# A change to a kernel

A Trainium2 kernel in raw Bass. Each change is traced through the code before it is run; then its result is given, and at the end why.

## The inputs

From the reference program:

~~~python
kernel_name = 'mk_lm_tower_d2_tok_ids256_r4_e459e1'
~~~

The reference program's inputs, by name, type and shape:

~~~text
x: int32 [8, 1024]
L0_tok_emb_table: float32 [256, 64]
L0_tok_W1: float32 [64, 128]
L0_tok_b1: float32 [64]
L0_tok_W2: float32 [64, 64]
L0_tok_b2: float32 [64]
L0_tok_gamma: float32 [64]
L0_tok_beta: float32 [64]
L0_attn_wq: float32 [512, 65]
L0_attn_wv: float32 [512, 65]
L0_attn_wk: float32 [8, 64]
L0_attn_fanout_w: float32 [64, 65]
L0_attn_a2a: int32 [255]
L0_ffn_W_gat: float32 [64, 16]
L0_ffn_att_src: float32 [4, 4]
L0_ffn_att_dst: float32 [4, 4]
L0_ffn_b_gat: float32 [16]
L0_ffn_ln_gamma: float32 [16]
L0_ffn_ln_beta: float32 [16]
L0_ffn_W1: float32 [4, 64, 128]
L0_ffn_b1: float32 [4, 128]
L0_ffn_W2: float32 [4, 128, 64]
L0_ffn_b2: float32 [4, 64]
L0_ffn_edge_index: int32 [2, 262144]
L1_attn_Wq: float32 [64, 64]
L1_attn_Wk: float32 [64, 64]
L1_attn_Wv: float32 [64, 64]
L1_ffn_router_w: float32 [8, 64]
L1_ffn_w1: float32 [8, 64, 64]
L1_ffn_b1: float32 [8, 64]
L1_ffn_w2: float32 [8, 64, 64]
L1_ffn_b2: float32 [8, 64]
~~~

## The kernel

This version passes the check below. Parts that the changes do not touch are left out, as marked.

~~~python
import concourse.bass as bass
from concourse import mybir
from concourse.alu_op_type import AluOpType as ALU
from contextlib import ExitStack
F32 = mybir.dt.float32
BF16 = mybir.dt.bfloat16
I32 = mybir.dt.int32
U8 = mybir.dt.uint8
F16 = mybir.dt.float16
ACT = mybir.ActivationFunctionType
AX = mybir.AxisListType
P = 128
BATCH, SEQ, D = 8, 1024, 64
NODES = BATCH * SEQ
TILES = NODES // P
EDGES = 262144
COLS = EDGES // P
KEY_BASE = 0x30000000
GH, GE = 4, 4
GF = GH * GE
ROW = GF + GH
OUT = ROW + GH
LOW = 1e30
ROUND = 1.5 * 2 ** 23
DROPPED = 1 << 20
class Stage(ExitStack):
    def __init__(self, nc, c):
        super().__init__()
        self.nc = nc
        c.stages += 1
        self.tag = f"s{c.stages}_"
        self.used, self.whole = c.used, c.whole
    def sb(self, name, shape, dt=F32):
        return self.enter_context(self.nc.sbuf_tensor(self.tag + name, shape, dt))
    def ps(self, name, shape, dt=F32):
        return self.enter_context(self.nc.psum_tensor(self.tag + name, shape, dt))
    def sem(self, name):
        s = self.enter_context(self.nc.semaphore(self.tag + name))
        self.used.append(s)
        return s
    def pool_sem(self, name):
        return self.whole.enter_context(self.nc.semaphore(self.tag + name))
# ... lines 43 to 45 left out
        def _(sp):
            for s in c.used:
                sp.sem_clear(s)
            c.used.clear()
class Done:
    def __init__(self, sem, base=0):
        self.sem, self.base, self.n = sem, base, 0
    def add(self, instruction, by=1):
        instruction.then_inc(self.sem, by)
        self.n += by
        return self.base + self.n
    def wait(self, engine):
        engine.wait_ge(self.sem, self.base + self.n)
# ... lines 59 to 76 left out
        def _(dve):
            dve.wait_ge(const_step, 2)
            nc.vector.tensor_copy(c.ident_b[:, :], c.ident[:, :])
            nc.vector.tensor_copy(c.upper_b[:, :], c.upper[:, :])
            nc.vector.tensor_copy(c.iota_b[:, :], c.iota_i[:, :])
            nc.vector.tensor_copy(c.part_f[:, :], c.part_i[:, :])
# ... lines 83 to 89 left out
class Norm:
    def __init__(self, nc, ctx, name, T, n):
        self.nc, self.T, self.n = nc, T, n
        self.mean = ctx.sb(name + "_mean", [P, T])
        self.var = ctx.sb(name + "_var", [P, T])
        self.std = ctx.sb(name + "_std", [P, T])
        self.inv = ctx.sb(name + "_inv", [P, T])
        self.var_ready = ctx.sem(name + "_var_ready")
        self.std_ready = ctx.sem(name + "_std_ready")
# ... lines 99 to 119 left out
def token_tables(nc, c, w, tab_h, tab_x, tab_xt):
    with Stage(nc, c) as ctx:
        sb = ctx.sb
        sem = ctx.sem
# ... lines 124 to 130 left out
        loaded, hid_done, act_done, out_done, x_done, xt_done, step = map(
            sem, ("loaded", "hid_done", "act_done", "out_done", "x_done", "xt_done", "step"))
        n1, n2 = Norm(nc, ctx, "n1", 2, D), Norm(nc, ctx, "n2", 2, D)
        with nc.Block() as block:
            @block.sync
            def _(sp):
                load_all(sp, [(emb_t[:, :], w["emb_t"]), (w1_t[:, :], w["tok_w1_t"]), (b1[:, :], w["tok_b1"]),
                              (w2_t[:, :], w["tok_w2_t"]), (gamma[:, :], on_every_partition(w["tok_gamma"], D)),
                              (beta[:, :], on_every_partition(w["tok_beta"], D))], loaded)
# ... lines 140 to 152 left out
            def _(act):
                act.wait_ge(loaded, 16 * 6)
                act.wait_ge(hid_done, 1)
                nc.scalar.activation(hid[0:D, :], hid_ps[:, :], ACT.Relu, bias=b1[:, 0:1]).then_inc(act_done, 1)
                n1.root(act)
                n2.root(act)
            @block.vector
            def _(dve):
# ... lines 161 to 175 left out
                nc.vector.tensor_tensor(tab_x[:, :, :], centred[:, :, :], n2.wide(n2.inv), ALU.mult).then_inc(x_done, 1)
                dve.wait_ge(xt_done, 1)
                nc.vector.tensor_copy(tab_xt[0:D, :], xt_ps[:, :])
class WordTiles:
    HALF, BLOCKS, PAIRS = 64, VOCAB // 64, HEADS0 // 2
    UNITS = BLOCKS * PAIRS * HALF
    AHEAD = 8
    def __init__(self, nc, s):
        sb = s.sb
# ... lines 185 to 191 left out
        self.gap = sb("gap", [P, self.AHEAD, VOCAB])
        self.dist = sb("dist", [P, self.BLOCKS * self.PAIRS, VOCAB])
# ... lines 194 to 207 left out
        pair, block = row // 4, row % 4
# ... lines 209 to 220 left out
def word_projections(nc, c, w, tab_xt, t):
    HALF, BLOCKS, PAIRS = t.HALF, t.BLOCKS, t.PAIRS
    with Stage(nc, c) as ctx:
        sb, ps, sem = ctx.sb, ctx.ps, ctx.sem
# ... lines 225 to 229 left out
        loaded, consts, picked, q_done, q_read, k_done, v_done, v_read, keys_ready, step = map(
            sem, ("loaded", "consts", "picked", "q_done", "q_read", "k_done", "v_done", "v_read", "keys_ready", "step"))
        with nc.Block() as block:
            @block.sync
            def _(sp):
                load_all(sp, [(wq_t[:, :, :, :], w["wq_t"].rearrange("i (a h o) -> i a h o", a=PAIRS, h=2)),
                              (wv_t[:, :, :, :], w["wv_t"].rearrange("i (a h o) -> i a h o", a=PAIRS, h=2)),
                              (wk[:, :], w["wk_pairs"]), (t.fan_t[:, :], w["fan_t"]),
                              (t.fan_b[:, :], w["fan_t"][D:D + 1, :].to_broadcast([P, D]))], loaded)
            @block.gpsimd
            def _(pool):
                nc.gpsimd.memset(t.pick[:, :], 0.0)
                nc.gpsimd.iota(block_word_i[:, :], [[HALF, BLOCKS]], base=0, channel_multiplier=1).then_inc(consts, 1)
# ... lines 243 to 267 left out
            def _(dve):
# ... lines 269 to 287 left out
                for b in range(BLOCKS):
                    dve.wait_ge(v_done, b + 1)
                    nc.vector.tensor_copy(t.value[:, b], v_ps[:, :, :]).then_inc(v_read, 1)
                dve.wait_ge(keys_ready, 1)
                dve.wait_ge(k_done, 2)
                nc.vector.tensor_scalar_mul(t.key_sum[:, :], k_ps[:, 0:PAIRS * BLOCKS], -1.0 / D ** 0.5)
            @block.scalar
# ... lines 295 to 301 stand in the diff
        e = sb("e", [P, 2, BLOCKS, PAIRS, VOCAB])
# ... lines 303 to 311 stand in the diff
        turn_ps = [ps(f"turn_ps{j}", [D, 4, P]) for j in range(2)]
        cleared, e_ready, counted, weighed_ready, den_done, num_done, num_read, gate_in, gate_out, turn_in, turned, turn_out, step = map(
            sem, ("cleared", "e_ready", "counted", "weighed_ready", "den_done", "num_done", "num_read", "gate_in", "gate_out", "turn_in",
                  "turned", "turn_out", "step"))
        with nc.Block() as block:
            @block.gpsimd
# ... lines 318 to 323 stand in the diff
                    r = slice(h * HALF, (h + 1) * HALF)
                    nc.scalar.activation(e[r, h].rearrange("p b a v -> p (b a) v"), t.dist[r, :, :], ACT.Exp).then_inc(e_ready, 1)
                act.wait_ge(gate_in, 1)
                nc.scalar.activation(gate[:, :, :, :], total[:, :, :, :], ACT.Exp, scale=-1.702).then_inc(gate_out, 1)
            @block.tensor
            def _(pe):
                pe.wait_ge(cleared, 2)
                pe.wait_ge(e_ready, 2)
                pe.wait_ge(counted, 1)
# ... lines 333 to 359 left out
                pe.wait_ge(turn_out, 2 * BATCH // 4)
# ... lines 361 to 366 left out
            def _(dve):
                done = Done(step)
                v = nc.vector
                for b in range(BLOCKS):
                    for s in range(BATCH):
                        done.wait(dve)
                        done.add(v.scalar_tensor_tensor(
                            match[:, :], words[:, s * SEQ:(s + 1) * SEQ], t.block_word[:, b:b + 1], chosen[:, :],
                            ALU.is_equal, ALU.mult, accum_out=count[:, b, s:s + 1]))
                done.wait(dve)
                dve.sem_inc(counted, 1)
                for b in range(BLOCKS):
                    for a in range(PAIRS):
                        last = v.tensor_tensor(weighed[:, b, a], count[:, b].unsqueeze(2).to_broadcast([P, BATCH, D]),
# ... lines 381 to 386 stand in the diff
                done.wait(dve)
                done.add(v.reciprocal(inv[:, :, :, :], inv[:, :, :, :]))
                done.wait(dve)
                n = 0
                for dh in range(2):
                    for head in range(HEADS0):
                        dve.wait_ge(num_done, n + 1)
                        v.tensor_tensor(part[:, n % 2], num_ps[n % 2][:, :, :], inv[:, dh, head].unsqueeze(2).to_broadcast([P, BATCH, D]),
                                        ALU.mult).then_inc(num_read, 1)
# ... lines 396 to 401 stand in the diff
                dve.wait_ge(gate_out, 1)
                done.add(v.tensor_scalar_add(gate[:, :, :, :], gate[:, :, :, :], 1.0))
                done.wait(dve)
                done.add(v.reciprocal(gate[:, :, :, :], gate[:, :, :, :]))
                done.wait(dve)
                v.tensor_tensor(gate[:, :, :, :], gate[:, :, :, :], total[:, :, :, :], ALU.mult).then_inc(turn_in, 1)
                for n in range(2 * BATCH // 4):
                    dve.wait_ge(turned, n + 1)
                    v.tensor_copy(mixed_t[0:D, n // 2, (n % 2) * 4:(n % 2) * 4 + 4], turn_ps[n % 2][:, :, :]).then_inc(turn_out, 1)
                done.add(v.tensor_tensor(base[:, :, :], tab_h[:, :, :], tab_x[:, :, :], ALU.add))
# ... lines 412 to 420 left out
GC = 16
COL_GROUPS = COLS // GC
NAME_UNITS = 2
def name_edges(nc, c, w, codes, lo_row, hi_row, wt):
    NH = NODES // P
    KEYS_A = 255
    with Stage(nc, c) as ctx:
        sb = ctx.sb
# ... lines 429 to 441 left out
        chosen = turns.sb("chosen", [P, SEQ // P])
        turn_ps = [turns.ps(f"turn_ps{j}", [P, COLS // 2], BF16) for j in range(4)]
        tok_ps, chosen_ps = turns.ps("tok_ps", [P, NH]), turns.ps("chosen_ps", [P, SEQ // P])
        loaded, src_in, made, step, codes_ready, tok_ready, names_ready, turned, turned_sb, tok_turned, counted, sent = (
            ctx.sem(s) for s in ("loaded", "src_in", "made", "step", "codes_ready", "tok_ready", "names_ready", "turned", "turned_sb",
                                 "tok_turned", "counted", "sent"))
        with turns, nc.Block() as block:
            @block.gpsimd
            def _(pool):
                nc.gpsimd.iota(place_i[:, :], [[1, SEQ]], base=0, channel_multiplier=0)
                nc.gpsimd.memset(named_i[:, :], -1).then_inc(made, 1)
# ... lines 453 to 465 left out
            def _(pe):
# ... lines 467 to 479 left out
                last.then_inc(counted, 1)
            @block.scalar
            def _(act):
                for n, tile in enumerate((lo_t, hi_t)):
                    for j in range(2):
                        act.wait_ge(turned, 2 * n + j + 1)
                        nc.scalar.copy(tile[:, j * COLS // 2:(j + 1) * COLS // 2], turn_ps[2 * n + j][:, :]).then_inc(turned_sb, 1)
            @block.vector
            def _(dve):
# ... lines 489 to 517 left out
                dve.wait_ge(counted, 1)
# ... lines 519 to 535 left out
        kept = sb("kept", [P, 2, GC * P // 2], F16)
# ... lines 537 to 542 left out
        with nc.Block() as block:
            @block.sync
            def _(sp):
                lo_rows = lo_row.rearrange("(g n) -> g n", n=GC * P)
                hi_rows = hi_row.rearrange("(g s n) -> g s n", s=2, n=GC * P // 2)
                for g in range(COL_GROUPS):
                    if g >= 4:
                        sp.wait_ge(hot_ready, g - 3)
                    sp.dma_start(lo[:, g % 4], lo_rows[g:g + 1, :].to_broadcast([P, GC * P])).then_inc(lo_in[g % 4], 16)
                    if g >= 4:
                        sp.wait_ge(kept_ready, g - 3)
                    for s in range(2):
                        sp.dma_start(hi[s * NH:(s + 1) * NH, g % 4], hi_rows[g, s:s + 1, :].to_broadcast([NH, GC * P // 2])).then_inc(hi_in[g % 4], 16)
            @block.vector
            def _(dve):
                v = nc.vector
                def compare(g):
# ... lines 560 to 562 left out
                    v.tensor_scalar(hot[:, g % 2], lo[:, g % 4], c.part_f[:, 0:1], None, ALU.is_equal).then_inc(hot_ready, 1)
                def keep(g):
# ... lines 565 to 568 left out
                    v.scalar_tensor_tensor(kept[:, g % 2], hi[:, g % 4], half_p[:, 0:1], row_ps[g % 2][:, :],
                                           ALU.is_equal, ALU.mult).then_inc(kept_ready, 1)
# ... lines 571 to 603 left out
            def _(act):
                for band in range(COL_GROUPS // BAND):
                    wt.make_gaps(act, band * BAND * NAME_UNITS, (band + 1) * BAND * NAME_UNITS)
                    act.wait_ge(told, (band + 1) * BAND)
                    nc.scalar.copy(codes[:, band * BAND * GC:(band + 1) * BAND * GC],
                                   code_ps[band % 2][:, :, :, :].rearrange("p g s j -> p (g s j)")).then_inc(read, 1)
def sort_edges(nc, c, edge_index, codes, sorted_keys, wt):
# ... lines 611 to 613 left out
    with Stage(nc, c) as ctx:
        sb = ctx.sb
        dst, kind = sb("dst", [P, COLS], I32), sb("kind", [P, COLS], I32)
# ... lines 617 to 626 left out
        loaded, step, flipped, turned, evacuated, crossed = (
            ctx.sem(s) for s in ("loaded", "step", "flipped", "turned", "evacuated", "crossed"))
        with nc.Block() as block:
            @block.sync
            def _(sp):
                sp.dma_start(dst[:, :], edge_index[1].rearrange("(p c) -> p c", p=P)).then_inc(loaded, 16)
            @block.vector
            def _(dve):
# ... lines 635 to 676 left out
                for k in range(PHASES, LAST + 1):
                    if k > PHASES:
# ... lines 679 to 692 left out
                        dve.sem_inc(crossed, 1)
# ... lines 694 to 709 left out
            def _(pe):
# ... lines 711 to 727 left out
                wt.sum_gaps(pe, shares[-2], shares[-1])
            @block.scalar
            def _(act):
                for k in range(LAST - PHASES):
                    for i, tile in enumerate((rows[0], cols[0])):
                        wt.make_gaps(act, shares[2 * k + i], shares[2 * k + i + 1])
                        for n, q in enumerate(range(4)):
                            act.wait_ge(turned, 8 * k + 4 * i + n + 1)
                            nc.scalar.copy(tile[:, q * 4 * P:(q + 1) * 4 * P].rearrange("p (i n) -> p i n", i=4),
                                           turn_ps[q][:, :, :]).then_inc(evacuated, 1)
                wt.make_gaps(act, shares[-2], shares[-1])
# ... lines 739 to 781 stand in the diff
                sp.dma_start(earlier[1:P, :, :], part[0:P - 1, :, :]).then_inc(shifted, 16)
                sp.wait_ge(filled, 1)
# ... lines 784 to 792 stand in the diff
            def _(pe):
                pe.wait_ge(below_ready, 1)
                for t in range(TILES):
                    for k in range(2):
                        nc.tensor.matmul(lead_ps[t // 16][:, t % 16], below[:, t], change[:, k], start=(k == 0), stop=(k == 1))
                    last = nc.tensor.matmul(which_ps[:, t:t + 1], below[:, t], ones_b[:, :], start=True, stop=True)
                last.then_inc(matched, 1)
                nc.tensor.matmul(total_ps[:, :], c.ones[:, :], valid[:, :], start=True, stop=True).then_inc(matched, 1)
            @block.vector
            def _(dve):
# ... lines 803 to 810 left out
                v.tensor_copy(dst[:, :], dst_i[:, :]).then_inc(dst_ready, 1)
# ... lines 812 to 815 left out
                v.tensor_copy(part[:, :, :], part_i[:, :, :]).then_inc(part_ready, 1)
                dve.wait_ge(dst_ready, 1)
# ... lines 818 to 827 left out
                dve.wait_ge(part_ready, 1)
                dve.wait_ge(shifted, 32)
                done.add(v.tensor_tensor(change[:, :, :], part[:, :, :], earlier[:, :, :], ALU.subtract))
                done.wait(dve)
                dve.sem_inc(below_ready, 1)
                done.add(v.tensor_tensor(not_first[:, 1:COLS], dst[:, 1:COLS], dst[:, 0:COLS - 1], ALU.is_equal))
                done.add(v.tensor_tensor(not_first[:, 0:1], dst[:, 0:1], previous[:, :], ALU.is_equal))
                done.wait(dve)
                done.add(v.tensor_scalar(minus_low[:, :], not_first[:, :], -1.0, LOW, ALU.add, ALU.mult))
                done.add(v.tensor_reduce(has_none[:, :], not_first[:, :], AX.X, ALU.min))
                dve.wait_ge(matched, 1)
                for j in range(TILES // 16):
                    tiles = slice(16 * j, 16 * j + 16)
                    done.add(v.tensor_tensor(less[:, tiles], lead_ps[j][:, :, :], mine[:, tiles].unsqueeze(2).to_broadcast([P, 16, BLOCKS]),
                                             ALU.is_lt))
                done.wait(dve)
# ... lines 844 to 876 stand in the diff
        words_i = sb("words_i", [P, NODES], I32)
        named_i, named = sb("named_i", [P, 2], I32), sb("named", [P, 2])
        place_i, place = sb("place_i", [P, SEQ], I32), sb("place", [P, SEQ])
        names = sb("names", [P, 2, SEQ], BF16)
        ones_b = sb("ones_b", [P, P], BF16)
        count_ps = ctx.ps("named_ps", [P, 2, SEQ // 2])
        loaded, made, named_loaded, names_ready, counted, step = (
            ctx.sem(n) for n in ("loaded", "made", "named_loaded", "names_ready", "counted", "step"))
        with nc.Block() as block:
            @block.gpsimd
            def _(pool):
                nc.gpsimd.iota(place_i[:, :], [[1, SEQ]], base=0, channel_multiplier=0)
                nc.gpsimd.memset(named_i[:, :], -1).then_inc(made, 1)
            @block.sync
            def _(sp):
                sp.dma_start(words_i[:, :], on_every_partition(w["tokens"], NODES)).then_inc(loaded, 16)
                sp.wait_ge(made, 1)
                with nc.allow_non_contiguous_dma(reason="255 words"):
                    sp.dma_start(named_i[:, 0:1], w["a2a"][0:P].rearrange("(p o) -> p o", o=1)).then_inc(named_loaded, 16)
                    sp.dma_start(named_i[0:KEYS - P, 1:2], w["a2a"][P:KEYS].rearrange("(p o) -> p o", o=1)).then_inc(named_loaded, 16)
            @block.vector
            def _(dve):
# ... lines 899 to 907 left out
                dve.wait_ge(counted, 1)
# ... lines 909 to 912 left out
            def _(pe):
                pe.wait_ge(names_ready, 1)
                for q in range(2):
                    for j in range(2):
                        last = nc.tensor.matmul(count_ps[:, q], ones_b[:, :], names[:, j, q * (SEQ // 2):(q + 1) * (SEQ // 2)],
                                                start=(j == 0), stop=(j == 1))
                last.then_inc(counted, 1)
def look_up(nc, c, words, chosen, chosen_table, plain_table, node_t):
    HALF = SEQ // 2
    with Stage(nc, c) as ctx:
        sb = ctx.sb
# ... lines 924 to 927 left out
        step, hot_ready, hot_used, copied = (
            ctx.sem(n) for n in ("step", "hot_ready", "hot_used", "copied"))
# ... lines 930 to 968 left out
            def _(act):
                for s in range(BATCH):
                    for half in range(2):
                        act.wait_ge(hot_used, 2 * s + half + 1)
                        nc.scalar.copy(node_t[:, s * SEQ + half * HALF:s * SEQ + (half + 1) * HALF], node_ps[half][:, :]).then_inc(copied, 1)
def to_nodes(nc, c, node_t, h, add):
    T4 = 4
    with Stage(nc, c) as ctx:
# ... lines 977 to 980 left out
        with nc.Block() as block:
            @block.scalar
            def _(act):
                act.sem_inc(turned, 2)
                with act.Fori(0, TILES // T4 // 2) as i:
                    for half in range(2):
                        act.wait_ge(turned, 2 * i + (half + 1))
                        nc.scalar.copy(stage[:, half], by_tile[:, bass.ds(i * (2 * T4) + half * T4, T4)]).then_inc(staged, 1)
            @block.tensor
            def _(pe):
                with pe.Fori(0, TILES // T4 // 2) as i:
                    for half in range(2):
                        pe.wait_ge(staged, 2 * i + (half + 1))
                        pe.wait_ge(read, 2 * i + (half + 1))
                        pe.sem_inc(go, 1)
# ... lines 996 to 999 left out
            def _(dve):
                dve.sem_inc(read, 2)
# ... lines 1002 to 1011 left out
def norm_project(nc, c, h, x_t, weight, proj, add_back=False):
    with Stage(nc, c) as ctx:
        sb = ctx.sb
# ... lines 1015 to 1020 left out
        loaded, step, staged, turned, added, staged_t, copied, projected, read, go = (
            ctx.sem(s) for s in
            ("loaded", "step", "staged", "turned", "added", "staged_t", "copied", "projected", "read", "go"))
        norm = Norm(nc, ctx, "norm", TILES, D)
        LOOPS = TILES // T4 // 4
        with nc.Block() as block:
            @block.sync
            def _(sp):
                if n:
                    sp.dma_start(w_sb[:, :], weight).then_inc(loaded, 16)
            @block.vector
            def _(dve):
                done = Done(step)
                norm.centre(dve, done, h[:, :, :], centred[:, :, :], square[:, :, :])
                dve.sem_inc(turned, 2)
                dve.sem_inc(added, 2)
                def normalise(i, u):
# ... lines 1038 to 1041 left out
                    nc.vector.tensor_tensor(stage[:, u % 2], centred[:, tiles],
                                            norm.inv[:, tiles].unsqueeze(2).to_broadcast([P, T4, D]), ALU.mult).then_inc(staged, 1)
# ... lines 1044 to 1046 left out
                def keep(i, u):
                    dve.wait_ge(projected, 4 * i + (u + 1))
                    nc.vector.tensor_copy(proj[:, bass.ds(i * (4 * T4) + u * T4, T4)], proj_ps[u % 2][:, :, :]).then_inc(read, 1)
# ... lines 1050 to 1056 left out
            def _(pe):
                def turn(i, u):
                    pe.wait_ge(staged, 4 * i + (u + 1))
                    pe.wait_ge(copied, 4 * i + (u + 1))
                    pe.sem_inc(go, 1)
# ... lines 1062 to 1093 left out
        sb = ctx.sb
# ... lines 1095 to 1107 left out
            def _(sp):
                load_all(sp, [(w1_sb[0:D, :, :], w1), (b1_sb[:, :], b1), (w2_sb[:, :, :], w2),
                              (b2_sb[:, :, :], b2.rearrange("(o e) d -> o e d", o=1).to_broadcast([P, E, D]))], loaded)
# ... lines 1111 to 1140 left out
            def _(act):
                act.wait_ge(loaded, 16 * 4)
                with act.Fori(0, LOOPS) as i:
                    for half in range(2):
                        for e in range(4):
                            act.wait_ge(hid_done, i * 8 + (half * 4 + e + 1))
                            nc.scalar.activation(hid[:, half, e], hid_ps[e][:, :, :], ACT.Gelu, bias=b1_sb[:, e:e + 1]).then_inc(hid_read, 1)
# ... lines 1148 to 1184 left out
def top_two(nc, dve, done, score, gates, rank, top, exp_in, exp_out, act_ask, act_told, asked):
    E = score.shape[2]
    for e in range(E):
        mine = score[:, :, e:e + 1]
# ... lines 1189 to 1213 left out
        sb = ctx.sb
        att = sb("att", [P, 2, GF])
        own, heads, tmp = sb("own", [P, TILES, GH]), sb("heads", [P, TILES, GH]), sb("tmp", [P, 2, TILES, GF])
        loaded, step, ready = (ctx.sem(s) for s in ("loaded", "step", "ready"))
# ... lines 1218 to 1220 left out
            def _(sp):
                load_all(sp, [(att[:, 0], on_every_partition(w["att_src"], GF)), (att[:, 1], on_every_partition(w["att_dst"], GF))], loaded)
# ... lines 1223 to 1236 left out
            def _(pool):
                pool.wait_ge(ready, 2)
                for t in range(TILES):
                    nc.gpsimd.indirect_dma_start(start_rows, bass.IndirectOffsetOnAxis(ap=start_i[:, t:t + 1], axis=0),
                                                 heads[:, t], None, bounds_check=EDGES - 1, oob_is_err=False).then_inc(sent, 16)
                pool.wait_ge(sent, 16 * TILES)
def spread_heads(nc, c, start_rows, not_first, has_none, dst_term):
    with Stage(nc, c) as ctx:
        sb = ctx.sb
# ... lines 1246 to 1251 left out
        loaded, step, pair_ready, turned, carried, back = (
            ctx.sem(s) for s in ("loaded", "step", "pair_ready", "turned", "carried", "back"))
        with nc.Block() as block:
            @block.sync
            def _(sp):
                sp.dma_start(rows[:, :, :], start_rows.rearrange("(p c) f -> p c f", p=P)).then_inc(loaded, 16)
# ... lines 1258 to 1280 left out
            def _(pe):
                pe.wait_ge(pair_ready, 1)
                for k in range(2):
                    last = nc.tensor.transpose(turn_ps[:, k], pair[:, k], c.ident[:, :])
                last.then_inc(turned, 1)
                pe.wait_ge(carried, 1)
                nc.tensor.transpose(back_ps[:, :], carry[:, 0:P], c.ident[0:GH, 0:GH]).then_inc(back, 1)
# ... lines 1288 to 1290 left out
        sb = ctx.sb
# ... lines 1292 to 1296 left out
        loaded, step, normed, turned, copied, projected = (
            ctx.sem(s) for s in ("loaded", "step", "normed", "turned", "copied", "projected"))
# ... lines 1299 to 1301 left out
            def _(sp):
                sp.dma_start(gat_w[:, :], w["gat_w"]).then_inc(loaded, 16)
# ... lines 1304 to 1336 left out
            def _(act):
                norm.root(act)
                act.wait_ge(turned, 1)
                for j in range(5):
                    m = min(4, N - 4 * j)
                    nc.scalar.copy(x_t[:, j * 4 * P:(j * 4 + m) * P].rearrange("d (a p) -> d a p", p=P), turn_ps[j][:, 0:m]).then_inc(copied, 1)
def lay_codes(nc, c, sorted_keys, code_row, masks):
    with Stage(nc, c) as ctx:
        sb = ctx.sb
# ... lines 1346 to 1349 left out
        step, ready, turned, copied, sent = (ctx.sem(s) for s in ("step", "ready", "turned", "copied", "sent"))
# ... lines 1351 to 1365 left out
            def _(pe):
                pe.wait_ge(ready, 1)
                for j in range(4):
                    for i in range(4):
                        last = nc.tensor.transpose(turn_ps[j][:, i], code[:, (4 * j + i) * P:(4 * j + i + 1) * P], c.ident[:, :])
                    last.then_inc(turned, 1)
            @block.scalar
            def _(act):
                for j in range(4):
                    act.wait_ge(turned, j + 1)
                    nc.scalar.copy(code_t[:, j * 4 * P:(j + 1) * 4 * P].rearrange("l (a p) -> l a p", p=P), turn_ps[j][:, :, :]).then_inc(copied, 1)
            @block.sync
            def _(sp):
                sp.wait_ge(copied, 4)
                sp.dma_start(code_row.rearrange("(a l p) -> l a p", l=P, p=P), code_t[:, :].rearrange("l (a p) -> l a p", p=P)).then_inc(sent, 16)
                sp.wait_ge(sent, 16)
EB = 128
# ... lines 1383 to 1385 left out
def aggregate(nc, c, w, code_row, masks, table, not_first, minus_low, dst_term, slot_rows, last_rows):
    with Stage(nc, c) as ctx:
        sb = ctx.sb
# ... lines 1389 to 1392 left out
        got = sb("got", [P, 2, EB, GF])
# ... lines 1394 to 1403 left out
        loaded, hot_ready, looked_up, slots_taken, taken, multiplied, step, ask, told, rows_ready, setup = (
            ctx.sem(s) for s in
            ("loaded", "hot_ready", "looked_up", "slots_taken", "taken", "multiplied", "step", "ask", "told", "rows_ready", "setup"))
        with nc.Block() as block:
            @block.sync
            def _(sp):
                sp.dma_start(att[:, :], on_every_partition(w["att_src"], GF)).then_inc(loaded, 16)
                groups = code_row.rearrange("(g n) -> g n", n=GC * P)
                for g in range(COL_GROUPS):
                    if g >= 4:
                        sp.wait_ge(hot_ready, GROUPS * (g - 3))
                    sp.dma_start(code[:, g % 4], groups[g:g + 1, :].to_broadcast([P, GC * P])).then_inc(code_in[g % 4], 16)
# ... lines 1416 to 1539 left out
def finish_graph(nc, c, w, end_i, start_i, no_edges, proj, own_score, slot_rows, last_rows, has_none, gates):
    with Stage(nc, c) as ctx:
        sb = ctx.sb
        sem = ctx.sem
        N8 = 8
        part = sb("part", [P, 3, ROW])
# ... lines 1546 to 1556 left out
        carry, empty = sb("carry", [P, TILES], BF16), sb("empty", [P, TILES])
        mine, before = sb("mine", [P, TILES, OUT]), sb("before", [P, TILES, 2 * ROW])
# ... lines 1559 to 1565 left out
        loaded, step, part_ready, turned, lines_ready, ask, told, turned_back, back_ready = map(
            sem, ("loaded", "step", "part_ready", "turned", "lines_ready", "ask", "told", "turned_back", "back_ready"))
        hot_ready, hot_turned, hot_free, hot_t_ready, found, found_read, go = map(
# ... lines 1569 to 1573 left out
            def _(sp):
                load_all(sp, [(gain[:, 0], on_every_partition(w["gat_b"], GF)), (gain[:, 1], on_every_partition(w["ln_gamma"], GF)),
                              (gain[:, 2], on_every_partition(w["ln_beta"], GF))], loaded)
            @block.gpsimd
            def _(pool):
                for t in range(TILES):
                    nc.gpsimd.indirect_dma_start(mine[:, t], None, slot_rows,
                                                 bass.IndirectOffsetOnAxis(ap=end_i[:, t:t + 1], axis=0)).then_inc(mine_in, 16)
# ... lines 1582 to 1728 left out
        sb = ctx.sb
        rank, top, sx = sb("rank", [P, TILES, E]), sb("top", [P, TILES]), sb("sx", [P, 2, TILES, E])
        step, ask, told = (ctx.sem(s) for s in ("step", "ask", "told"))
        with nc.Block() as block:
            @block.vector
            def _(dve):
                top_two(nc, dve, Done(step), logits, gates, rank, top, sx[:, 0], sx[:, 1], ask, told, 1)
            @block.scalar
            def _(act):
                act.wait_ge(ask, 1)
                nc.scalar.activation(sx[:, 1], sx[:, 0], ACT.Exp).then_inc(told, 1)
def project_columns(nc, c, w, x_t, q, k, v):
    KT = SEQ // P
    WIDE = SEQ // TILES
    with Stage(nc, c) as ctx:
# ... lines 1744 to 1746 left out
        with nc.Block() as block:
            @block.sync
            def _(sp):
                load_all(sp, [(wqkv[:, j], w[n]) for j, n in enumerate(("l1_wq_t", "l1_wk_t", "l1_wv_t"))], loaded)
            @block.scalar
            def _(act):
                with act.Fori(0, BATCH // 2) as i:
                    for half in range(2):
                        act.wait_ge(in_read, i * 10 + (half * 5 + 1))
                        nc.scalar.copy(x[:, half].rearrange("d (p t) -> d t p", t=TILES),
                                       x_t[:, :, bass.ds(i * (2 * WIDE) + half * WIDE, WIDE)]).then_inc(x_ready, 1)
            @block.tensor
            def _(pe):
                pe.sem_inc(in_read, 6)
                pe.wait_ge(loaded, 48)
                with pe.Fori(0, BATCH // 2) as i:
                    for half in range(2):
                        pe.wait_ge(x_ready, 2 * i + (half + 1))
                        for j in range(4):
                            pe.wait_ge(in_read, i * 10 + (half * 5 + j + 2))
                            pe.sem_inc(go, 1)
# ... lines 1768 to 1770 left out
                        pe.sem_inc(go, 1)
# ... lines 1772 to 1786 left out
def column_attention(nc, c, q, k, v, out_t):
    KT = SEQ // P
    MASK = -1e10
    with Stage(nc, c) as ctx:
        sb = ctx.sb
        sem = ctx.sem
# ... lines 1793 to 1796 left out
        peak, total = sb("peak", [P, KT]), sb("total", [P, KT])
        s_ps = [ctx.ps(f"s_ps{j}", [P, SEQ]) for j in range(3)]
        o_ps = ctx.ps("o_ps", [D, 2, 512])
        masked, key_ready, s_done, v_ready, step, peak_ready, exp_done, o_done, o_read, go = map(
            sem, ("masked", "key_ready", "s_done", "v_ready", "step", "peak_ready", "exp_done", "o_done", "o_read", "go"))
# ... lines 1802 to 1804 left out
        with nc.Block() as block:
            @block.gpsimd
            def _(pool):
# ... lines 1808 to 1812 left out
                with pool.Fori(0, BATCH - 1) as s:
                    for m in range(KT):
                        pool.wait_ge(s_done, s * KT + (m + 1))
                        pool.sem_inc(go, 1)
                        nc.gpsimd.tensor_copy(key[:, m], k[:, bass.ds(s * SEQ + (SEQ + m * P), P)]).then_inc(key_ready, 1)
            @block.scalar
            def _(act):
                def exponentials(s, m):
                    act.wait_ge(peak_ready, s * KT + (m + 1))
                    nc.scalar.activation(e[:, m, 0:width(m)], s_ps[m % 3][:, 0:width(m)], ACT.Exp, scale=D ** -0.5,
                                         bias=peak[:, m:m + 1], accum_out=total[:, m:m + 1]).then_inc(exp_done, 1)
                def sentence(s, last):
# ... lines 1825 to 1829 left out
                    nc.scalar.copy(out_t[:, bass.ds(s * SEQ, SEQ)].rearrange("d (a n) -> d a n", a=2), o_ps[:, :, :]).then_inc(o_read, 1)
# ... lines 1831 to 1835 left out
            def _(pe):
                pe.sem_inc(o_read, 1)
                pe.sem_inc(exp_done, 2)
                def scores(s, m):
# ... lines 1840 to 1842 left out
                    pe.sem_inc(go, 1)
# ... lines 1844 to 1873 left out
            def _(dve):
# ... lines 1875 to 1884 left out
                def divide(s, m):
                    dve.wait_ge(exp_done, s * KT + (m + 3))
                    nc.vector.reciprocal(total[:, m:m + 1], total[:, m:m + 1]).then_inc(divided, 1)
                    dve.wait_ge(divided, s * KT + (m + 1))
                    nc.vector.tensor_scalar(value[:, m], v[:, bass.ds(s, 1), m].squeeze(1),
                                            total[:, m:m + 1], None, ALU.mult).then_inc(v_ready, 1)
# ... lines 1891 to 1902 left out
class Constants:
    def __init__(self, nc, whole):
        def sb(name, shape, dt=F32):
            return whole.enter_context(nc.sbuf_tensor(name, shape, dt))
# ... lines 1907 to 1916 left out
        def _(sp):
            sp.dma_start(target, source).then_inc(moved, 16)
            sp.wait_ge(moved, 16)
def build_tower(nc, w, out):
    def dram(name, shape, dt=F32):
        return nc.dram_tensor(name, shape, dt).ap()
    sorted_dst, start_rows = dram("sorted_dst", (EDGES // BLOCK, BLOCK)), dram("start_rows", (EDGES, GH))
# ... lines 1924 to 1926 left out
    with ExitStack() as whole:
# ... lines 1928 to 1930 left out
        with Stage(nc, c) as s:
            gates = s.sb("gates", [P, TILES, GE])
            start_i, end_i = s.sb("start_i", [P, TILES], I32), s.sb("end_i", [P, TILES], I32)
            no_edges = s.sb("no_edges", [P, TILES])
            has_none, last_rows = s.sb("has_none", [P, 1]), s.sb("last_rows", [P, OUT])
            not_first, minus_low = s.sb("not_first", [P, COLS], BF16), s.sb("minus_low", [P, COLS], BF16)
            masks = s.sb("masks", [P, SLOTS, COLS], U8)
            table = s.sb("table", [P, SPLITS, GROUPS, SLOTS, GF], BF16)
            proj, own_score = s.sb("proj", [P, TILES, GF]), s.sb("own_score", [P, TILES, GH])
            with Stage(nc, c) as t:
                tab_h, tab_x, tab_xt = t.sb("tab_h", [P, 2, D]), t.sb("tab_x", [P, 2, D]), t.sb("tab_xt", [D + 1, VOCAB])
                words, chosen = t.sb("words", [P, NODES], BF16), t.sb("chosen", [P, SEQ])
                chosen_table, plain_table = t.sb("chosen_table", [P, 2, BATCH, D]), t.sb("plain_table", [P, 2, D])
# ... lines 1944 to 1949 stand in the diff
                        sorted_keys = v.sb("sorted_keys", [P, COLS])
                        with Stage(nc, c) as z:
                            codes = z.sb("codes", [P, COLS])
# ... lines 1953 to 1960 stand in the diff
                    node_t = u.sb("node_t", [D, NODES])
                    look_up(nc, c, words, chosen, chosen_table, plain_table, node_t)
                    to_nodes(nc, c, node_t[:, :], h, False)
            with Stage(nc, c) as t:
                x_t = t.sb("x_t", [D, TILES, P])
# ... lines 1966 to 1968 left out
            with Stage(nc, c) as u:
                dst_term = u.sb("dst_term", [P, GH, COLS])
# ... lines 1971 to 2047 left out
~~~

## The check

Each version is built for the chip and then run in the instruction-level simulator with its race detector on. The run must end, and the outputs must be finite and agree with the reference within bounds. A version can fail by a data race, a semaphore race, a deadlock, NaN or inf, wrong values, a read of memory that it has not written, or a refusal by the build. The simulator fills memory that was never written with NaN and refuses most reads of bytes that still belong to an earlier tile.

## Change 1, to the kernel above

~~~diff
--- before.py
+++ after.py
@@ -295,7 +295,7 @@
             def _(act):
                 act.wait_ge(keys_ready, 1)
                 nc.scalar.mul(t.negkey[:, :], key[:, :, :].rearrange("p a u -> p (a u)"), -1.0)
-def word_values(nc, c, w, tab_h, tab_x, t, words, chosen, chosen_table, plain_table):
+def word_values(nc, c, w, tab_h, tab_x, t, words, chosen, chosen_table, plain_table, bounds):
     HALF, BLOCKS, PAIRS = t.HALF, t.BLOCKS, t.PAIRS
     with Stage(nc, c) as ctx:
         sb, ps, sem = ctx.sb, ctx.ps, ctx.sem
@@ -303,9 +303,9 @@
         count, match = sb("count", [P, BLOCKS, BATCH]), sb("match", [P, SEQ])
         weighed = sb("weighed", [P, BLOCKS, PAIRS, BATCH, D])
         inv = sb("inv", [P, 2, HEADS0, BATCH])
-        total, part = sb("total", [P, 2, BATCH, D]), sb("part", [P, 2, BATCH, D])
-        gate = sb("gate", [P, 2, BATCH, D])
-        mixed_t = sb("mixed_t", [D + 1, 2, BATCH, P])
+        total = sb("total", [P, 2, BATCH, D])
+        gate, part = (t.gap[:, 4 * j:4 * j + 4].rearrange("p (d a) (b e) -> p d (a b) e", d=2, e=D) for j in range(2))
+        mixed_t = t.dist[0:D + 1, 0:BATCH].rearrange("p (d a) (b n) -> p d (a b) n", d=2, n=P)
         base = sb("base", [P, 2, D])
         num_ps = [ps(f"num_ps{j}", [P, BATCH, D]) for j in range(2)]
         den_ps = ps("den_ps", [P, 2, HEADS0, BATCH])
@@ -318,6 +318,10 @@
             def _(pool):
                 for h in range(2):
                     nc.gpsimd.memset(e[(1 - h) * HALF:(2 - h) * HALF, h], 0.0).then_inc(cleared, 1)
+                bounds.gather(pool)
+            @block.sync
+            def _(sp):
+                bounds.shift(sp)
             @block.scalar
             def _(act):
                 for h in range(2):
@@ -381,6 +385,7 @@
                                                t.value[:, b, a].unsqueeze(1).to_broadcast([P, BATCH, D]), ALU.mult)
                 last.then_inc(weighed_ready, 1)
                 done.add(v.memset(total[:, :], 0.0))
+                dve.wait_ge(e_ready, 2)
                 done.add(v.memset(mixed_t[D:D + 1, :, :, :], 1.0))
                 dve.wait_ge(den_done, 1)
                 done.add(v.tensor_scalar_add(inv[:, :, :, :], den_ps[:, :, :, :], 1.0))
@@ -396,6 +401,8 @@
                         dve.wait_ge(num_read, n + 1)
                         done.wait(dve)
                         done.add(v.tensor_tensor(total[:, dh], total[:, dh], part[:, n % 2], ALU.add))
+                        if n >= 4:
+                            bounds.bound_step(dve, n - 4)
                         n += 1
                 done.wait(dve)
                 dve.sem_inc(gate_in, 1)
@@ -739,43 +746,85 @@
                 wt.read_row(act, wt.UNITS // wt.HALF - 1)
 BLOCK = 64
 BLOCKS = COLS // BLOCK
-def find_segments(nc, c, sorted_keys, sorted_dst, start_rows, not_first, minus_low, has_none, start_i, end_i, empty):
+class Bounds:
+    def __init__(self, nc, s, sorted_dst, start_i, end_i, empty):
+        sb = s.sb
+        self.nc, self.sorted_dst, self.start_i, self.end_i, self.empty = nc, sorted_dst, start_i, end_i, empty
+        self.block_i, self.mine = sb("block_i", [P, TILES], I32), sb("mine", [P, TILES])
+        self.got = sb("got", [P, TILES, BLOCK])
+        self.total, self.after, self.found = sb("total", [P, 1]), sb("after", [P, TILES]), sb("found", [P, TILES])
+        self.start, self.count = sb("start", [P, TILES]), sb("count", [P, TILES])
+        self.got_in = s.pool_sem("got_in")
+        self.counted, self.start_ready, self.next_in, self.ended = (s.sem(n) for n in ("counted", "start_ready", "next_in", "ended"))
+    def gather(self, pool):
+        for t in range(TILES):
+            self.nc.gpsimd.indirect_dma_start(self.got[:, t], None, self.sorted_dst,
+                                              bass.IndirectOffsetOnAxis(ap=self.block_i[:, t:t + 1], axis=0)).then_inc(self.got_in, 16)
+    def shift(self, sp):
+        sp.wait_ge(self.start_ready, 1)
+        with self.nc.allow_non_contiguous_dma(reason="one column"):
+            sp.dma_start(self.after[0:P - 1, TILES - 1:TILES], self.start[1:P, 0:1]).then_inc(self.next_in, 16)
+    def bound_step(self, dve, n):
+        v, got, half = self.nc.vector, self.got, slice(0, TILES // 2)
+        if n == 0:
+            dve.wait_ge(self.got_in, 16 * TILES)
+            v.tensor_copy(self.after[:, TILES - 1:TILES], self.total[:, :]).then_inc(self.ended, 1)
+        if n in (0, 1):
+            half = slice(n * TILES // 2, (n + 1) * TILES // 2)
+            v.tensor_tensor(got[:, half], got[:, half], self.mine[:, half].unsqueeze(2).to_broadcast([P, TILES // 2, BLOCK]),
+                            ALU.is_lt).then_inc(self.counted, 1)
+        elif n in (2, 3):
+            half = slice((n - 2) * TILES // 2, (n - 1) * TILES // 2)
+            dve.wait_ge(self.counted, n - 1)
+            v.tensor_reduce(self.count[:, half], got[:, half], AX.X, ALU.add).then_inc(self.counted, 1)
+        elif n == 4:
+            dve.wait_ge(self.counted, 4)
+            dve.wait_ge(self.ended, 1)
+            v.scalar_tensor_tensor(self.start[:, :], self.found[:, :], float(BLOCK), self.count[:, :], ALU.mult, ALU.add).then_inc(self.start_ready, 1)
+        elif n == 5:
+            dve.wait_ge(self.start_ready, 1)
+            v.tensor_copy(self.after[:, 0:TILES - 1], self.start[:, 1:TILES]).then_inc(self.ended, 1)
+        elif n == 8:
+            dve.wait_ge(self.next_in, 16)
+            dve.wait_ge(self.ended, 2)
+            v.tensor_tensor(self.empty[:, :], self.after[:, :], self.start[:, :], ALU.is_equal).then_inc(self.ended, 1)
+        elif n == 9:
+            dve.wait_ge(self.ended, 3)
+            v.tensor_scalar(self.after[:, :], self.after[:, :], -1.0, 0.0, ALU.add, ALU.max).then_inc(self.ended, 1)
+            v.scalar_tensor_tensor(self.start[:, :], self.empty[:, :], float(DROPPED), self.start[:, :], ALU.mult, ALU.add).then_inc(self.ended, 1)
+        elif n == 10:
+            dve.wait_ge(self.ended, 5)
+            v.tensor_copy(self.end_i[:, :], self.after[:, :])
+            v.tensor_copy(self.start_i[:, :], self.start[:, :])
+def find_segments(nc, c, sorted_keys, bounds, start_rows, not_first, minus_low, has_none):
     with Stage(nc, c) as ctx:
         sb = ctx.sb
         dst_i, dst = sb("dst_i", [P, COLS], I32), sb("dst", [P, COLS])
-        previous, zero_fill = sb("previous", [P, 1]), sb("zero_fill", [P, COLS])
+        previous = sb("previous", [P, 1])
+        zero_fill = bounds.got[:, TILES // 2:TILES].rearrange("p t n -> p (t n)")
         node_i = sb("node_i", [P, TILES, P], I32)
-        mine_i, mine = sb("mine_i", [P, TILES], I32), sb("mine", [P, TILES])
+        mine_i, mine = sb("mine_i", [P, TILES], I32), bounds.mine
         lead, below = sb("lead", [P, 1]), sb("below", [P, TILES, P], BF16)
         part_i, part = sb("part_i", [P, 2, BLOCKS], I32), sb("part", [P, 2, BLOCKS])
         earlier, change = sb("earlier", [P, 2, BLOCKS]), sb("change", [P, 2, BLOCKS], BF16)
         ones_b = sb("ones_b", [P, 1], BF16)
-        less, found = sb("less", [P, TILES, BLOCKS]), sb("found", [P, TILES])
-        block_i = sb("block_i", [P, TILES], I32)
-        got = node_i[:, 0:TILES // 2, :].rearrange("p t n -> p (t n)").bitcast(F32).rearrange("p (t n) -> p t n", n=BLOCK)
-        valid, total, after = sb("valid", [P, 1]), sb("total", [P, 1]), sb("after", [P, TILES])
-        start, count = sb("start", [P, TILES]), sb("count", [P, TILES])
+        less = bounds.got[:, 0:TILES // 2].rearrange("p t (two b) -> p (t two) b", two=2)
+        found, block_i = bounds.found, bounds.block_i
+        valid, which = sb("valid", [P, 1]), sb("which", [P, TILES])
         lead_ps = [ctx.ps(f"lead_ps{j}", [P, 16, BLOCKS]) for j in range(TILES // 16)]
         which_ps, total_ps = ctx.ps("which_ps", [P, TILES]), ctx.ps("total_ps", [P, 1])
-        names, filled, step, dst_ready, part_ready, shifted, kept, below_ready, matched, blocks_ready, start_ready, next_in = (
-            ctx.sem(s) for s in ("names", "filled", "step", "dst_ready", "part_ready", "shifted", "kept", "below_ready", "matched",
-                                 "blocks_ready", "start_ready", "next_in"))
-        got_in = ctx.pool_sem("got_in")
+        names, filled, step, dst_ready, part_ready, shifted, kept, below_ready, matched = (
+            ctx.sem(s) for s in ("names", "filled", "step", "dst_ready", "part_ready", "shifted", "kept", "below_ready", "matched"))
         with nc.Block() as block:
             @block.gpsimd
             def _(pool):
                 nc.gpsimd.iota(node_i[:, :, :], [[1, TILES], [TILES, P]], base=0, channel_multiplier=0)
                 nc.gpsimd.iota(mine_i[:, :], [[1, TILES]], base=0, channel_multiplier=TILES).then_inc(names, 1)
                 nc.gpsimd.memset(zero_fill[:, :], 0.0).then_inc(filled, 1)
-                pool.wait_ge(blocks_ready, 1)
-                pool.wait_ge(kept, 16)
-                for t in range(TILES):
-                    nc.gpsimd.indirect_dma_start(got[:, t], None, sorted_dst,
-                                                 bass.IndirectOffsetOnAxis(ap=block_i[:, t:t + 1], axis=0)).then_inc(got_in, 16)
             @block.sync
             def _(sp):
                 sp.wait_ge(dst_ready, 1)
-                sp.dma_start(sorted_dst.rearrange("(p b) n -> p (b n)", p=P), dst[:, :]).then_inc(kept, 16)
+                sp.dma_start(bounds.sorted_dst.rearrange("(p b) n -> p (b n)", p=P), dst[:, :]).then_inc(kept, 16)
                 with nc.allow_non_contiguous_dma(reason="one column"):
                     sp.dma_start(previous[1:P, :], dst[0:P - 1, COLS - 1:COLS]).then_inc(shifted, 16)
                 sp.wait_ge(part_ready, 1)
@@ -784,9 +833,6 @@
                 for q in range(GH):
                     sp.dma_start(start_rows.rearrange("(p c) o -> p (c o)", p=P)[:, q * COLS:(q + 1) * COLS],
                                  zero_fill[:, :]).then_inc(filled, 16)
-                sp.wait_ge(start_ready, 1)
-                with nc.allow_non_contiguous_dma(reason="one column"):
-                    sp.dma_start(after[0:P - 1, TILES - 1:TILES], start[1:P, 0:1]).then_inc(next_in, 16)
                 sp.wait_ge(filled, 1 + 16 * GH)
                 sp.wait_ge(kept, 16)
             @block.tensor
@@ -844,33 +890,13 @@
                 done.add(v.tensor_reduce(found[:, :], less[:, :, :], AX.X, ALU.add))
                 done.wait(dve)
                 done.add(v.tensor_scalar(found[:, :], found[:, :], -1.0, 0.0, ALU.add, ALU.max))
-                done.add(v.tensor_scalar(start[:, :], which_ps[:, :], -1.0, float(BLOCKS), ALU.add, ALU.mult))
-                done.wait(dve)
-                done.add(v.tensor_tensor(found[:, :], found[:, :], start[:, :], ALU.add))
-                done.wait(dve)
-                v.tensor_copy(block_i[:, :], found[:, :]).then_inc(blocks_ready, 1)
+                done.add(v.tensor_scalar(which[:, :], which_ps[:, :], -1.0, float(BLOCKS), ALU.add, ALU.mult))
+                done.wait(dve)
+                done.add(v.tensor_tensor(found[:, :], found[:, :], which[:, :], ALU.add))
+                done.wait(dve)
+                v.tensor_copy(block_i[:, :], found[:, :])
                 dve.wait_ge(matched, 2)
-                done.add(v.tensor_copy(total[:, :], total_ps[:, :]))
-                done.wait(dve)
-                done.add(v.tensor_copy(after[:, TILES - 1:TILES], total[:, :]))
-                dve.wait_ge(got_in, 16 * TILES)
-                done.add(v.tensor_tensor(got[:, :, :], got[:, :, :], mine[:, :].unsqueeze(2).to_broadcast([P, TILES, BLOCK]), ALU.is_lt))
-                done.wait(dve)
-                done.add(v.tensor_reduce(count[:, :], got[:, :, :], AX.X, ALU.add))
-                done.wait(dve)
-                done.add(v.scalar_tensor_tensor(start[:, :], found[:, :], float(BLOCK), count[:, :], ALU.mult, ALU.add))
-                done.wait(dve)
-                dve.sem_inc(start_ready, 1)
-                done.add(v.tensor_copy(after[:, 0:TILES - 1], start[:, 1:TILES]))
-                dve.wait_ge(next_in, 16)
-                done.wait(dve)
-                done.add(v.tensor_tensor(empty[:, :], after[:, :], start[:, :], ALU.is_equal))
-                done.add(v.tensor_scalar(after[:, :], after[:, :], -1.0, 0.0, ALU.add, ALU.max))
-                done.wait(dve)
-                done.add(v.tensor_copy(end_i[:, :], after[:, :]))
-                done.add(v.scalar_tensor_tensor(start[:, :], empty[:, :], float(DROPPED), start[:, :], ALU.mult, ALU.add))
-                done.wait(dve)
-                v.tensor_copy(start_i[:, :], start[:, :])
+                v.tensor_copy(bounds.total[:, :], total_ps[:, :])
 def load_words(nc, c, w, words, chosen):
     with Stage(nc, c) as ctx:
         sb = ctx.sb
@@ -1944,6 +1970,7 @@
                 token_tables(nc, c, w, tab_h, tab_x, tab_xt)
                 load_words(nc, c, w, words, chosen)
                 with Stage(nc, c) as u:
+                    bounds = Bounds(nc, u, sorted_dst, start_i, end_i, no_edges)
                     wt = WordTiles(nc, u)
                     word_projections(nc, c, w, tab_xt, wt)
                     with Stage(nc, c) as v:
@@ -1953,8 +1980,8 @@
                             name_edges(nc, c, w, codes, lo_row, hi_row, wt)
                             sort_edges(nc, c, w["edges"], codes, sorted_keys, wt)
                         lay_codes(nc, c, sorted_keys, code_row, masks)
-                        find_segments(nc, c, sorted_keys, sorted_dst, start_rows, not_first, minus_low, has_none, start_i, end_i, no_edges)
-                    word_values(nc, c, w, tab_h, tab_x, wt, words, chosen, chosen_table, plain_table)
+                        find_segments(nc, c, sorted_keys, bounds, start_rows, not_first, minus_low, has_none)
+                    word_values(nc, c, w, tab_h, tab_x, wt, words, chosen, chosen_table, plain_table, bounds)
                 clear_semaphores(nc, c)
                 kind_table(nc, c, w, chosen_table, plain_table, table)
                 with Stage(nc, c) as u:
~~~

### Trace

1. The hunks, in order.
- `word_values` gains the parameter `bounds`.
- `gate` and `part` become views of `t.gap`, and `mixed_t` a view of `t.dist`. Three tiles go.
- Pool gains `bounds.gather`, and a sync stream runs `bounds.shift`.
- DVE gains `dve.wait_ge(e_ready, 2)` before the memset of `mixed_t[D:D + 1]`.
- The head loop calls `bounds.bound_step(dve, n - 4)` from n = 4.
- A new class `Bounds` holds `block_i, mine, got, total, after, found, start, count`, the semaphores `counted, start_ready, next_in, ended`, and the pool semaphore `got_in`.
- `find_segments` uses `bounds.got` for `zero_fill` and `less`, adds `which`, and loses the gather, the shift and the tail arithmetic, with `blocks_ready`, `start_ready`, `next_in` and `got_in`.
- `build_tower` makes `Bounds` in stage `u` and passes it on.

2. Shapes of the views. TILES = 64, COLS = 2048, BLOCK = 64, and BLOCKS = 32 in `find_segments`. `got` is [128, 64, 64] F32.
- `zero_fill` is tiles 32..63, 32*64 = 2048 = COLS.
- `less` is tiles 0..31 with 64 split as (2, 32), giving [128, 64, 32], as before. The two halves are disjoint, so Pool's memset and DVE's compares do not meet.
- `t.gap` is [128, 8, 256] if VOCAB is 256, as `tab_h`'s two halves of 128 and `len 256` in the kernel name suggest. Four rows with d=2, e=64 give a=2, b=4, so [128, 2, 8, 64]. The strides 256 and 64 merge.
- `t.dist[0:65, 0:8]` with d=2, n=128 gives a=4, b=2, so [65, 2, 8, 128], again mergeable. It needs BLOCKS*PAIRS >= 8.
All are F32 by `sb`'s default, the same as the tiles replaced.

3. Does anything still use `gap` or `dist` when they are overwritten? The printed `make_gaps` and `sum_gaps` calls lie in `name_edges` and `sort_edges`, and `sort_edges` ends with `wt.read_row(act, ...)`. Those blocks precede `word_values`. In `word_values` Act reads `t.dist[r, :, :]` for Exp, each with `then_inc(e_ready, 1)`. The first DVE write into `dist` is the memset on partition 64, behind `e_ready >= 2`, so both reads are finished. The later copies into `mixed_t[0:D]` follow that wait in DVE's stream. Partition 64 is a quadrant start. `part` and `gate` are disjoint rows of `gap`: 4..7 and 0..3. Closed.

4. Block order. `block_i`, `found`, `mine` and `bounds.total` are written in `find_segments` and read in `word_values`. The gather's old waits on `blocks_ready` and `kept` are gone. DVE's last copies, `v.tensor_copy(block_i...)` and `v.tensor_copy(bounds.total...)`, carry no increment. The printed program hands data between Blocks this way already: `tab_xt` is closed by an unincremented copy and used by PE in a later Block, and `start_i` likewise was read by Pool. Completion of engine work at a Block's end is therefore what the kernel's structure rests on. SP's DMAs here are different and need their semaphores: SP still ends with `sp.wait_ge(kept, 16)` and `sp.wait_ge(filled, 1 + 16 * GH)`. So the DRAM write of `sorted_dst` has landed and the four reads of `zero_fill` have finished before the gather overwrites `got`.

5. The remaining `find_segments` arithmetic. `which` is read from `which_ps` after the existing `matched >= 1`, which is the increment of the last `which_ps` matmul. `found` is added after `done.wait`, then copied to `block_i` after another. `total_ps` is read after `matched >= 2`. `less` is wholly written before its reduce. No remaining wait names a removed semaphore.

6. The steps by hand, with step = n - 4.
- Step 0: `got_in >= 1024`, all 64 gathers at 16 each. `after[:, 63] = total`, `ended` = 1. Tiles 0..31 compared, `counted` = 1.
- Step 1: tiles 32..63, `counted` = 2.
- Step 2: `counted >= 1`, reduce 0..31, `counted` = 3. Step 3: `counted >= 2`, reduce 32..63, `counted` = 4.
- Step 4: `counted >= 4`, `ended >= 1`, `start` written, `start_ready` = 1.
- Step 5: `after[:, 0:63]`, `ended` = 2.
- Step 8: `next_in >= 16`, `ended >= 2`, `empty`, `ended` = 3.
- Step 9: `ended >= 3`, two ops, `ended` = 5. Step 10: `ended >= 5`, both integer copies.

7. Can `counted >= 1` be met by the wrong increment? Both step 0 and step 1 increment it on DVE. The Trainium skill's PSUM page calls VectorE's queue strict FIFO, so step 0's increment comes first. Besides, step 1 is followed by the head loop's own `dve.wait_ge(num_read, n + 1)` waits on later DVE instructions. At step 3 the value 2 covers steps 0 and 1, in the same order. A semaphore race does not form.

8. The shift DMA. SP waits `start_ready >= 1`, then writes `after[0:127, 63]`. Step 0 also wrote that column; step 4 waited `ended >= 1` before the instruction that raises `start_ready`, so the order is DVE copy, then DMA. Step 5 writes columns 0..62 only, and both it and the DMA merely read `start`. The in-place rewrite of `start` in step 9 follows `next_in >= 16`, the full count, which is what the skill's DMA page requires. `after[127, 63]` keeps `total`, as before.

9. In-place hazards in step 9: `after` is rewritten after step 8's read, proved by `ended >= 3`; `start` reads `empty` after the same wait. The two ops touch different outputs. Step 10 needs both, and waits for 5. The values equal the old sequence: `empty`, then max(after - 1, 0), then start + DROPPED*empty.

10. Does the loop reach step 10? It runs 2*HEADS0 trips; step 10 needs n = 14, so HEADS0 >= 8. HEADS0 is defined in lines left out. With 4 heads `start_i` would stay unwritten; with 8, n ends at 15 and all steps run. The printed lines do not fix it. Steps spaced to 10 suit sixteen trips, and PAIRS = 4 fits the dist view.

11. Deadlock? DVE at n = 4 waits for the gathers, which follow only two unblocked memsets on Pool. SP waits on DVE's step 4, and DVE waits on SP four trips later. In the head loop PE's `num_done` depends on earlier `num_read` work. No cycle.

12. Space. `Bounds` takes 16384 + 7*256 or less, about 18 KB, throughout stage `u`. `word_values` gives back `part` 4 KB, `gate` 4 KB and `mixed_t` 8 KB; `find_segments` gives back `zero_fill` 8 KB, `less` 8 KB and the small tiles. In `name_edges` and `sort_edges` the 18 KB is pure growth, and their totals cannot be formed from the printed lines. Names: the tag of stage `u` prefixes `total`, `counted` and the rest, so the local ones do not clash; `WordTiles`' unseen names are not settled.

13. Weighing. No fault was met in the printed lines. The riskiest new access is the gather into `got` over `zero_fill` without a wait of its own, closed by `sp.wait_ge(filled, 1 + 16 * GH)` and `sp.wait_ge(kept, 16)` at the end of the earlier Block. The remaining doubt is space in the sorting stages and HEADS0. The forecast is a pass.

Verdict before the run: it passes the check (chance of passing: 82 in 100).

### Result

The version passed the check. It also gave the right result on a Trainium2 chip.

## Why change 1 passed

A near version failed with a data race:

~~~text
RaceCondition: Single-core race (core 0)
WRITE(s6_after) without proper synchronization with prior op WRITE(s6_after) which is DVE instruction #1175, but this WRITE is only synchronized with DVE instructions through #1174. The current op is SDMA packets on HWDGE queue of SP (qSPDynamicHW) engines 0 (#413 on engine 0).
Prior Instruction I-10542 : DVE TensorCopy out=[dt.float32@s6_after_set+63:[[64, 128], [1, 1]]] in=[dt.float32@s6_total_set:[[1, 128], [1, 1]]]  update:S[s6_ended]++1
[cut]
~~~

From that version to this one:

~~~diff
--- before.py
+++ after.py
@@ -769,4 +769,5 @@
         if n == 0:
             dve.wait_ge(self.got_in, 16 * TILES)
+            v.tensor_copy(self.after[:, TILES - 1:TILES], self.total[:, :]).then_inc(self.ended, 1)
         if n in (0, 1):
             half = slice(n * TILES // 2, (n + 1) * TILES // 2)
@@ -779,6 +780,6 @@
         elif n == 4:
             dve.wait_ge(self.counted, 4)
+            dve.wait_ge(self.ended, 1)
             v.scalar_tensor_tensor(self.start[:, :], self.found[:, :], float(BLOCK), self.count[:, :], ALU.mult, ALU.add).then_inc(self.start_ready, 1)
-            v.tensor_copy(self.after[:, TILES - 1:TILES], self.total[:, :]).then_inc(self.ended, 1)
         elif n == 5:
             dve.wait_ge(self.start_ready, 1)
~~~

The place most easily broken is `after[:, TILES - 1:TILES]`, which two agents write. DVE fills the column on all partitions from `total`; SP's DMA then overwrites partitions 0 to 126 with the next partition's `start`, leaving `total` on 127. The DMA waits only on `start_ready`.

In this version the copy stands at step 0 and raises `ended`. Step 4 holds `dve.wait_ge(self.ended, 1)` before the instruction that raises `start_ready`. So SP's `sp.wait_ge(self.start_ready, 1)` implies that the copy has completed.

In the near version the copy came after the `scalar_tensor_tensor` that raises `start_ready`. The message shows the result: the DMA write of `s6_after` is synchronized with DVE only through #1174, while the TensorCopy from `s6_total` to `s6_after` column 63 is #1175. Nothing ordered the two writes; had the copy landed last, `total` would replace the neighbour's start.

The rule comes from the message and the code: a semaphore wait covers the instructions whose completion it implies, not a later one on the same queue. The move puts the copy ahead of the `scalar_tensor_tensor` that raises `start_ready`, which makes its completion part of what `start_ready` signals; the added wait says so explicitly.

The trace in hindsight. The forecast was right, and step 8 decided it: it names the copy, the `ended >= 1` wait and the DMA in that order. Step 13 ranked another access, the gather over `zero_fill`, as riskiest; the near version broke at the `after` column instead.

Step 2 is false where it reads `len 256` in the kernel name: the name has `ids256`. Step 12's "16384 + 7*256 or less" is a true upper bound: six [P, 64] four-byte tiles (`block_i`, `mine`, `after`, `found`, `start`, `count`) and the [P, 1] `total` give 6*256 + 4 beside `got`, so 17924 bytes per partition.

Steps 2, 10 and 12 rested on left-out values of VOCAB, PAIRS, HEADS0 and the stage totals. The pass settles that the build had space and that step 10 was reached. Step 4 inferred completion at a Block's end from the kernel's structure.

To carry over. When a DMA overwrites part of a tile that a compute engine also writes, check that the semaphore the DMA waits on implies that the earlier compute write has completed, and that the write does not stand after the instruction that raises it.
